# Larger one-hot mark units for the on-chip table lookup: unit boundaries, mark buffer count and scratch size

A Trainium2 kernel in raw Bass, reviewed for correctness before it was run.

## The reference

~~~python
import numpy as np
import jax
import jax.numpy as jnp
def _softmax(x, axis=-1):
    return jax.nn.softmax(x, axis=axis)
def _gelu(x):
    return jax.nn.gelu(x, approximate=True)
def _silu(x):
    return jax.nn.silu(x)
def _sigmoid(x):
    return jax.nn.sigmoid(x)
def _layernorm(x, axis=-1, eps=1e-05):
    m = jnp.mean(x, axis=axis, keepdims=True)
    v = jnp.var(x, axis=axis, keepdims=True)
    return (x - m) / jnp.sqrt(v + eps)
def _scatter_add(tgt, idx, src, axis=0):
    return tgt.at[idx].add(src)
def _segment_sum(src, seg, n):
    return jax.ops.segment_sum(src, seg, n)
kernel_name = 'mk_dlrm_tower_d1_rec_r8_637d7f'
def setup_inputs(seed: int=0):
    np.random.seed(seed)
    _w = jnp.asarray
    def _rec_inputs():
        import jax
        import jax.numpy as jnp
        _tk = jax.random.key(seed)
        dense_ctx = jax.random.normal(jax.random.fold_in(_tk, 190), (512, 16), jnp.float32)
        ids = jnp.stack([jax.random.randint(jax.random.fold_in(_tk, 200 + f), (512,), 0, v, jnp.int32) for f, v in enumerate([1250, 1000, 1000, 1250, 12500, 12500, 1250, 125000, 1000, 12500, 1250, 1250, 1000, 1250, 12500, 1000, 12500, 1000, 1000, 1250, 1250, 12500, 1000, 1000, 1250, 1000, 12500])], axis=1)
        tbl_0 = 0.05 * jax.random.normal(jax.random.fold_in(_tk, 500 + 0), (1250, 128), jnp.float32)
        tbl_1 = 0.05 * jax.random.normal(jax.random.fold_in(_tk, 500 + 1), (1000, 128), jnp.float32)
        tbl_2 = 0.05 * jax.random.normal(jax.random.fold_in(_tk, 500 + 2), (1000, 128), jnp.float32)
        tbl_3 = 0.05 * jax.random.normal(jax.random.fold_in(_tk, 500 + 3), (1250, 128), jnp.float32)
        tbl_4 = 0.05 * jax.random.normal(jax.random.fold_in(_tk, 500 + 4), (12500, 128), jnp.float32)
        tbl_5 = 0.05 * jax.random.normal(jax.random.fold_in(_tk, 500 + 5), (12500, 128), jnp.float32)
        tbl_6 = 0.05 * jax.random.normal(jax.random.fold_in(_tk, 500 + 6), (1250, 128), jnp.float32)
        tbl_7 = 0.05 * jax.random.normal(jax.random.fold_in(_tk, 500 + 7), (125000, 128), jnp.float32)
        tbl_8 = 0.05 * jax.random.normal(jax.random.fold_in(_tk, 500 + 8), (1000, 128), jnp.float32)
        tbl_9 = 0.05 * jax.random.normal(jax.random.fold_in(_tk, 500 + 9), (12500, 128), jnp.float32)
        tbl_10 = 0.05 * jax.random.normal(jax.random.fold_in(_tk, 500 + 10), (1250, 128), jnp.float32)
        tbl_11 = 0.05 * jax.random.normal(jax.random.fold_in(_tk, 500 + 11), (1250, 128), jnp.float32)
        tbl_12 = 0.05 * jax.random.normal(jax.random.fold_in(_tk, 500 + 12), (1000, 128), jnp.float32)
        tbl_13 = 0.05 * jax.random.normal(jax.random.fold_in(_tk, 500 + 13), (1250, 128), jnp.float32)
        tbl_14 = 0.05 * jax.random.normal(jax.random.fold_in(_tk, 500 + 14), (12500, 128), jnp.float32)
        tbl_15 = 0.05 * jax.random.normal(jax.random.fold_in(_tk, 500 + 15), (1000, 128), jnp.float32)
        tbl_16 = 0.05 * jax.random.normal(jax.random.fold_in(_tk, 500 + 16), (12500, 128), jnp.float32)
        tbl_17 = 0.05 * jax.random.normal(jax.random.fold_in(_tk, 500 + 17), (1000, 128), jnp.float32)
        tbl_18 = 0.05 * jax.random.normal(jax.random.fold_in(_tk, 500 + 18), (1000, 128), jnp.float32)
        tbl_19 = 0.05 * jax.random.normal(jax.random.fold_in(_tk, 500 + 19), (1250, 128), jnp.float32)
        tbl_20 = 0.05 * jax.random.normal(jax.random.fold_in(_tk, 500 + 20), (1250, 128), jnp.float32)
        tbl_21 = 0.05 * jax.random.normal(jax.random.fold_in(_tk, 500 + 21), (12500, 128), jnp.float32)
        tbl_22 = 0.05 * jax.random.normal(jax.random.fold_in(_tk, 500 + 22), (1000, 128), jnp.float32)
        tbl_23 = 0.05 * jax.random.normal(jax.random.fold_in(_tk, 500 + 23), (1000, 128), jnp.float32)
        tbl_24 = 0.05 * jax.random.normal(jax.random.fold_in(_tk, 500 + 24), (1250, 128), jnp.float32)
        tbl_25 = 0.05 * jax.random.normal(jax.random.fold_in(_tk, 500 + 25), (1000, 128), jnp.float32)
        tbl_26 = 0.05 * jax.random.normal(jax.random.fold_in(_tk, 500 + 26), (12500, 128), jnp.float32)
        _rk = jax.random.fold_in(_tk, 7)
        W_top1 = 0.0521996 * jax.random.normal(jax.random.fold_in(_tk, 801), (367, 512), jnp.float32)
        W_top2 = 0.0441942 * jax.random.normal(jax.random.fold_in(_tk, 802), (512, 256), jnp.float32)
        W_top3 = 0.0625 * jax.random.normal(jax.random.fold_in(_tk, 803), (256, 1), jnp.float32)
        b_top1 = jnp.zeros((512,), jnp.float32)
        b_top2 = jnp.zeros((256,), jnp.float32)
        return (dense_ctx, ids, tbl_0, tbl_1, tbl_2, tbl_3, tbl_4, tbl_5, tbl_6, tbl_7, tbl_8, tbl_9, tbl_10, tbl_11, tbl_12, tbl_13, tbl_14, tbl_15, tbl_16, tbl_17, tbl_18, tbl_19, tbl_20, tbl_21, tbl_22, tbl_23, tbl_24, tbl_25, tbl_26, W_top1, b_top1, W_top2, b_top2, W_top3)
    dense_ctx, ids, tbl_0, tbl_1, tbl_2, tbl_3, tbl_4, tbl_5, tbl_6, tbl_7, tbl_8, tbl_9, tbl_10, tbl_11, tbl_12, tbl_13, tbl_14, tbl_15, tbl_16, tbl_17, tbl_18, tbl_19, tbl_20, tbl_21, tbl_22, tbl_23, tbl_24, tbl_25, tbl_26, W_top1, b_top1, W_top2, b_top2, W_top3 = _rec_inputs()
    def _L0_rec_setup():
        import jax, jax.numpy as jnp
        import numpy as np
        key = jax.random.key(seed)
        B, F, D = (2048, 27, 128)
        inputs = jax.random.normal(key, (B, F, D), dtype=jnp.float32)
        return {'inputs': inputs, 'num_feas': F}
    _L0_rec_all = _L0_rec_setup()
    _L0_rec_in = {k: v for k, v in _L0_rec_all.items() if k in ()}
    del _L0_rec_all
    return {'dense_ctx': dense_ctx, 'ids': ids, 'tbl_0': tbl_0, 'tbl_1': tbl_1, 'tbl_2': tbl_2, 'tbl_3': tbl_3, 'tbl_4': tbl_4, 'tbl_5': tbl_5, 'tbl_6': tbl_6, 'tbl_7': tbl_7, 'tbl_8': tbl_8, 'tbl_9': tbl_9, 'tbl_10': tbl_10, 'tbl_11': tbl_11, 'tbl_12': tbl_12, 'tbl_13': tbl_13, 'tbl_14': tbl_14, 'tbl_15': tbl_15, 'tbl_16': tbl_16, 'tbl_17': tbl_17, 'tbl_18': tbl_18, 'tbl_19': tbl_19, 'tbl_20': tbl_20, 'tbl_21': tbl_21, 'tbl_22': tbl_22, 'tbl_23': tbl_23, 'tbl_24': tbl_24, 'tbl_25': tbl_25, 'tbl_26': tbl_26, 'W_top1': W_top1, 'b_top1': b_top1, 'W_top2': W_top2, 'b_top2': b_top2, 'W_top3': W_top3}
def reference(dense_ctx, ids, tbl_0, tbl_1, tbl_2, tbl_3, tbl_4, tbl_5, tbl_6, tbl_7, tbl_8, tbl_9, tbl_10, tbl_11, tbl_12, tbl_13, tbl_14, tbl_15, tbl_16, tbl_17, tbl_18, tbl_19, tbl_20, tbl_21, tbl_22, tbl_23, tbl_24, tbl_25, tbl_26, W_top1, b_top1, W_top2, b_top2, W_top3):
    import jax
    import jax.numpy as jnp
    def _L0_rec_ref(inputs, num_feas):
        import jax, jax.numpy as jnp
        import numpy as np
        dot_products = jnp.einsum('bnd,bmd->bnm', inputs, inputs)
        r, c = np.tril_indices(num_feas, k=-1)
        flat_interactions = dot_products[:, c, r]
        return flat_interactions
    e = jnp.stack([tbl_0[ids[:, 0]], tbl_1[ids[:, 1]], tbl_2[ids[:, 2]], tbl_3[ids[:, 3]], tbl_4[ids[:, 4]], tbl_5[ids[:, 5]], tbl_6[ids[:, 6]], tbl_7[ids[:, 7]], tbl_8[ids[:, 8]], tbl_9[ids[:, 9]], tbl_10[ids[:, 10]], tbl_11[ids[:, 11]], tbl_12[ids[:, 12]], tbl_13[ids[:, 13]], tbl_14[ids[:, 14]], tbl_15[ids[:, 15]], tbl_16[ids[:, 16]], tbl_17[ids[:, 17]], tbl_18[ids[:, 18]], tbl_19[ids[:, 19]], tbl_20[ids[:, 20]], tbl_21[ids[:, 21]], tbl_22[ids[:, 22]], tbl_23[ids[:, 23]], tbl_24[ids[:, 24]], tbl_25[ids[:, 25]], tbl_26[ids[:, 26]]], axis=1)
    z = _L0_rec_ref(e, 27)
    z = z.reshape(z.shape[0], -1)
    h = jnp.concatenate([z, dense_ctx], axis=1)
    h = jnp.maximum(h @ W_top1 + b_top1, 0.0)
    h = jnp.maximum(h @ W_top2 + b_top2, 0.0)
    y = h @ W_top3
    return y
_drawn_inputs = setup_inputs
def setup_inputs(seed=0):
    import zlib
    import numpy as np
    out = dict(_drawn_inputs(seed))
    spreads = {'b_top1': (0.0, 0.1), 'b_top2': (0.0, 0.1)}
    factors = {}
    for name, (base, spread) in spreads.items():
        noise = np.random.default_rng([zlib.crc32(name.encode()), seed]).standard_normal(out[name].shape)
        drawn = base * np.exp(spread * noise) if base else spread * noise
        out[name] = jnp.asarray(drawn.astype(out[name].dtype))
    for name, factor in factors.items():
        out[name] = (out[name] * factor).astype(out[name].dtype)
    return out
~~~

## The kernel before

This version passed the check below.

~~~python
from contextlib import ExitStack
import concourse.bass as bass
from concourse import mybir
F32 = mybir.dt.float32
F32R = mybir.dt.float32r
I32 = mybir.dt.int32
ALU = mybir.AluOpType
ACT = mybir.ActivationFunctionType
B, F, D = 512, 27, 128
DENSE, H1, H2 = 16, 512, 256
P = 128
STRIP = 32
BANK = 512
M1, M2 = H1 // P, H2 // P
TILES = [(b, P) for b in range(0, B, P)]
TP = 125
TP_EVEN = TP // 16 * 16
FOUND = [(1, 0, 8), (2, 0, 8), (8, 0, 8), (12, 0, 8), (15, 0, 8), (17, 0, 8), (18, 0, 8), (22, 0, 8), (23, 0,
         8), (25, 0, 8), (0, 128, 10), (3, 128, 10)]
JOBS = [(s0, B - s0) for _, s0, _ in FOUND]
CHUNKS = [c for _, _, c in FOUND]
MOST = max(CHUNKS)
NEEDED = [len([1 for s0, _ in JOBS if s0 <= b0]) for b0, _ in TILES]
MARK_SIZE = 1024
def chunks(n):
    return 1 << (MARK_SIZE // n).bit_length() - 1
UNITS = [(j, c, c + chunks(n)) for j, (_, n) in enumerate(JOBS) for c in range(0, CHUNKS[j], chunks(n))]
def units_of(j):
    return [u for u in UNITS if u[0] == j]
HALF = [units_of(j)[(len(units_of(j)) + 1) // 2][1] for j in range(len(JOBS))]
def chunks_in(j, h):
    return (0, HALF[j]) if h == 0 else (HALF[j], CHUNKS[j])
def units_in(j, h):
    return [u for u in units_of(j) if (u[1] >= HALF[j]) == bool(h)]
BY_ACT = [u for u in UNITS if u[0] >= 1 and u[2] == CHUNKS[u[0]]]
BY_DVE = [u for u in UNITS if u not in BY_ACT]
MB = 8
MARK_BUFS, RAW_BUFS, SPLIT_BUFS, ROW_BUFS = MB, 3, 3, 2
IDS_BANKS, AWAY_BUFS = 3, 2
def through(units, j):
    return len([u for u in units if u[0] <= j])
def lows(j):
    return j + 1
PLACES = [f for f in range(F) if f not in [x for x, _, _ in FOUND]] + [f for f, _, _ in FOUND[::-1]]
def place_of(j):
    return F - 1 - j
N_GATHERED = [F - n for n in NEEDED]
SLOTS = max(N_GATHERED)
AT_ID = [sum(N_GATHERED[:i]) for i in range(len(TILES))]
PER_BANK = BANK // P
F_PITCH = -(-F // PER_BANK) * PER_BANK
GROUPS = [[range(g, min(g + PER_BANK, ng)) for g in range(0, ng, PER_BANK)] for ng in N_GATHERED]
RING_BANKS = 3
K_STEPS = (F - 1) // 2
PAIRS = F * K_STEPS
BLOCKS = -(-(PAIRS + DENSE) // P)
PAIRS_IN = [min(P, PAIRS - c * P) for c in range(BLOCKS)]
K_IN = [min(P, PAIRS + DENSE - c * P) for c in range(BLOCKS)]
DENSE_AT = PAIRS_IN[-1]
EARLY = P // K_STEPS + 1
MIDDLE = 2 * P // K_STEPS + 1
WARM_FIRST = 5
WARM_SECOND = 0
GRAM_PARTS = 4
ORDER = """
find 0 0, find 0 1, find 1 0, find 1 1, turn 0 0, find 2 0, find 2 1, find 3 0, find 3 1, find 4 0
turn 0 1, find 4 1, turn 0 2, find 5 0, turn 0 3, find 5 1, turn 0 4, find 6 0, find 6 1, find 7 0
find 7 1, turn 1 0, find 8 0, find 8 1, find 9 0, turn 1 1, find 9 1, find 10 0, turn 1 2, turn 1 3
find 10 1, gram 0 0, gram 0 1, find 11 0, gram 0 2, gram 0 3, find 11 1, turn 2 0, turn 2 1, gram 1 0
gram 1 1, gram 1 2, pairs 0 0, pairs 0 1, turn 2 2, pairs 0 2, gram 1 3, turn 2 3, l1 0 0, l1 0 1
l1 0 2, l1 0 3, l1 0 4, gram 2 0, gram 2 1, gram 2 2, pairs 1 0, turn 3 0, pairs 1 1, pairs 1 2
l2 0 0, l2 0 1, gram 2 3, l3 0, l1 1 0, turn 3 1, l1 1 1, l1 1 2, l1 1 3, l1 1 4, l2 1 0, pairs 2 0
l2 1 1, pairs 2 1, pairs 2 2, turn 3 2, l3 1, l1 2 0, turn 3 3, l1 2 1, gram 3 0, gram 3 1, l1 2 2
l1 2 3, l1 2 4, gram 3 2, gram 3 3, l2 2 0, l2 2 1, pairs 3 0, pairs 3 1, l3 2, pairs 3 2, l1 3 0
l1 3 1, l1 3 2, l1 3 3, l1 3 4, l2 3 0, l2 3 1, l3 3
"""
def steps():
    words = [w.split() for w in ORDER.replace("\n", ",").split(",") if w.strip()]
    return [(kind, *(int(n) for n in at)) for kind, *at in words]
STEPS = steps()
PACE = """
8 marks_used 1, 10 marks_used 3, 12 marks_used 6, 14 marks_used 8, 16 marks_used 10, 18 marks_used 13
20 marks_used 15, 22 marks_used 18, 24 marks_used 20, 26 turned 4, 28 marks_used 25, 30 marks_used 27
32 marks_used 30, 34 turned 6, 36 marks_used 35, 38 marks_used 38, 40 turned 9, 42 gram_part 2
44 gram_part 3, 46 marks_used 50, 48 gram_part 5, 50 products 2, 52 l1_done 1, 54 gram_part 7, 56 paired 6
58 products 3, 60 l1_done 7
"""
def paces():
    rows = [w.split() for w in PACE.replace("\n", ",").split(",") if w.strip()]
    return {int(gather): (of, int(value)) for gather, of, value in rows}
def takes(step):
    kind, i, *part = step
    if kind == "find":
        return [(kind, i)] if part[0] == 0 else []
    if kind in ("l1", "l2"):
        return [(kind, i, m) for m in range(M1 if kind == "l1" else M2)] if part[0] == 0 else []
    return [] if kind == "gram" else [step]
RING = [use for s in STEPS for use in takes(s)]
MOVED = [s for s in STEPS if s[0] == "turn" or s[0] == "find" and s[2] == 1]
TURNS = [s for s in STEPS if s[0] == "turn"]
def in_ring(moved):
    return RING.index(moved[:2] if moved[0] == "find" else moved)
LAST_OF = [max(e for e, s in enumerate(MOVED)
               if (s[1] <= i if s[0] == "turn" else JOBS[s[1]][0] <= TILES[i][0])) for i in range(len(TILES))]
FIRST_RING = max(in_ring(s) for s in MOVED[:LAST_OF[0] + 1]) + 1
LAST_OF[0] = max(e for e, s in enumerate(MOVED) if in_ring(s) < FIRST_RING)
LATE_RING = len([use for s in STEPS[:STEPS.index(("find", len(JOBS) - 1, 1))] for use in takes(s)])
def ring_at(use):
    e = RING.index(use)
    if e >= LATE_RING:
        at = (e - LATE_RING) % (IDS_BANKS + RING_BANKS)
        return RING_BANKS + 2 + at if at < IDS_BANKS else at - IDS_BANKS
    return e % (RING_BANKS + 2 if e < FIRST_RING else RING_BANKS)
def marks_order():
    made, used, before = 0, 0, []
    for s in STEPS:
        n = min(len(UNITS), used + MARK_BUFS)
        before.append(UNITS[made:n])
        made = max(made, n)
        if s[0] == "find":
            used += len(units_in(s[1], s[2]))
    return before
def build(nc, ids, found_ids, tables, w1, w2, small, denseT, out):
    ctx = ExitStack()
    with ctx:
        def sb(name, shape, dt=F32):
            return ctx.enter_context(nc.sbuf_tensor(name, shape, dt))
        def pb(name, shape):
            return ctx.enter_context(nc.psum_tensor(name, shape, F32))
        def sem(name):
            return ctx.enter_context(nc.semaphore(name))
        ids_sb = sb("ids_sb", [P, sum(N_GATHERED)], I32)
        rows = sb("rows", [P, ROW_BUFS, SLOTS, D])
        rowsT = sb("rowsT", [P, B, F_PITCH])
        rowsT_f = rowsT[:, :, :].rearrange("p b f -> p f b")
        raw = sb("raw", [TP, RAW_BUFS, MOST * D])
        high = sb("high", [TP, SPLIT_BUFS, MOST * D], F32R)
        low = sb("low", [TP, SPLIT_BUFS, MOST * D], F32R)
        fids = sb("fids", [len(FOUND), B], I32)
        fids_r = sb("fids_r", [P, B], F32R)
        pick = sb("pick", [P, len(FOUND)], F32R)
        row_no_i = {c: sb(f"row_no_i{c}", [P, c], I32) for c in sorted(set(CHUNKS))}
        row_no = {c: sb(f"row_no{c}", [P, c]) for c in sorted(set(CHUNKS))}
        away = sb("away", [TP, AWAY_BUFS, MARK_SIZE])
        marks = sb("marks", [TP, MARK_BUFS, MARK_SIZE], F32R)
        gram = sb("gram", [P, F + K_STEPS, STRIP])
        pairs = sb("pairs", [P, F, K_STEPS])
        pairs_flat = pairs[:, :, :].rearrange("p a k -> p (a k)")
        zT = sb("zT", [P, BLOCKS, B])
        w1_sb = sb("w1_sb", [P, BLOCKS, H1])
        w2_sb = sb("w2_sb", [P, M1, H2])
        small_sb = sb("small_sb", [P, M1 + M2 + M2])
        b1_sb, b2_sb, w3_sb = small_sb[:, 0:M1], small_sb[:, M1:M1 + M2], small_sb[:, M1 + M2:]
        h1T = sb("h1T", [P, M1, P])
        h2T = sb("h2T", [P, M2, P])
        y_sb = sb("y_sb", [1, B])
        ident = sb("ident", [P, P])
        still = sb("still", [P, P])
        ring = pb("ring", [P, RING_BANKS, BANK])
        ids_ps = pb("ids_ps", [P, IDS_BANKS, BANK])
        gram_ps = pb("gram_ps", [P, STRIP, STRIP])
        ids_in = sem("ids_in")
        fids_in = sem("fids_in")
        first_half_in = [sem(f"first_half_in{h}") for h in range(2)]
        raw_in = [sem(f"raw_in{r}") for r in range(RAW_BUFS)]
        w1_in = sem("w1_in")
        w2_in = sem("w2_in")
        small_in = sem("small_in")
        dense_in = sem("dense_in")
        still_ready = sem("still_ready")
        ident_zero = sem("ident_zero")
        ident_ready = sem("ident_ready")
        row_no_made = sem("row_no_made")
        row_no_ready = sem("row_no_ready")
        gram_cleared = sem("gram_cleared")
        pick_ready = sem("pick_ready")
        fids_cleared = sem("fids_cleared")
        fids_ready = sem("fids_ready")
        row_in = [[sem(f"row_in{r}_{s}") for s in range(SLOTS)] for r in range(ROW_BUFS)]
        high_ready = sem("high_ready")
        low_ready = sem("low_ready")
        spread = sem("spread")
        first_marked = sem("first_marked")
        marked = sem("marked")
        marked_too = sem("marked_too")
        away_ready = sem("away_ready")
        marks_used = sem("marks_used")
        turned = sem("turned")
        taken = sem("taken")
        products = sem("products")
        gram_part = sem("gram_part")
        regrouped = sem("regrouped")
        repeated = sem("repeated")
        early_ready = sem("early_ready")
        middle_ready = sem("middle_ready")
        late_ready = sem("late_ready")
        paired = sem("paired")
        z_ready = sem("z_ready")
        z_ready_too = sem("z_ready_too")
        l1_done = sem("l1_done")
        h1_ready = sem("h1_ready")
        l2_done = sem("l2_done")
        h2_ready = sem("h2_ready")
        h2_ready_too = sem("h2_ready_too")
        l3_done = sem("l3_done")
        y_ready = sem("y_ready")
        out_done = sem("out_done")
        def ring_bank(use):
            at = ring_at(use)
            if at < RING_BANKS:
                return ring[:, at, :]
            if at >= RING_BANKS + 2:
                return ids_ps[:, at - RING_BANKS - 2, :]
            at = (at - RING_BANKS) * STRIP // 2
            return gram_ps[:, at:at + STRIP // 2, :].rearrange("p g j -> p (g j)")
        def mark_of(unit, c):
            n = JOBS[unit[0]][1]
            return marks[:, UNITS.index(unit) % MARK_BUFS, (c - unit[1]) * n:(c - unit[1] + 1) * n]
        def marks_of(unit):
            j, c0, c1 = unit
            return marks[:, UNITS.index(unit) % MARK_BUFS, 0:(c1 - c0) * JOBS[j][1]].rearrange(
                "p (c b) -> p c b", c=c1 - c0)
        def window(n, a0, a1):
            flat = gram[0:n, :, :].rearrange("p j i -> p (j i)")
            start = flat[:, (a0 + 1) * STRIP + a0:]
            return bass.AP(start.tensor, start.offset,
                           [list(start.ap[0]), [STRIP + 1, a1 - a0], [STRIP, K_STEPS]])
        block = ctx.enter_context(nc.Block())
        @block.sync
        def _(sp):
            sp.dma_start(ids_sb[:, :], ids).then_inc(ids_in, 16)
            for k, (f, _, c) in enumerate(FOUND):
                if k >= RAW_BUFS:
                    sp.wait_ge(low_ready, lows(k - RAW_BUFS))
                    if k == RAW_BUFS:
                        sp.wait_ge(marks_used, len(units_in(0, 0)))
                whole = tables[f].rearrange("(p r) d -> p (r d)", r=c)
                if k == 0:
                    for h in range(2):
                        d0, d1 = (x * D for x in chunks_in(k, h))
                        for p0, p1 in ((0, TP_EVEN), (TP_EVEN, TP)):
                            sp.dma_start(raw[p0:p1, k, d0:d1], whole[p0:p1, d0:d1]).then_inc(first_half_in[h], 16)
                else:
                    for p0, p1 in ((0, TP_EVEN), (TP_EVEN, TP)):
                        sp.dma_start(raw[p0:p1, k % RAW_BUFS, 0:c * D],
                                     whole[p0:p1, :]).then_inc(raw_in[k % RAW_BUFS], 16)
                if k == 1:
                    sp.dma_start(small_sb[:, :], small).then_inc(small_in, 16)
                if k == 4:
                    sp.dma_start(zT[DENSE_AT:DENSE_AT + DENSE, BLOCKS - 1, :], denseT).then_inc(dense_in, 16)
                if 4 <= k < 4 + BLOCKS:
                    c = k - 4
                    whole_16 = K_IN[c] // 16 * 16
                    for p0, p1 in ((0, whole_16), (whole_16, K_IN[c])):
                        if p1 > p0:
                            sp.dma_start(w1_sb[p0:p1, c, :], w1[c * P + p0:c * P + p1, :]).then_inc(w1_in, 16)
                if k == 4 + BLOCKS:
                    sp.dma_start(w2_sb[:, :, :], w2.rearrange("(m p) n -> p m n", p=P)).then_inc(w2_in, 16)
            sp.wait_ge(y_ready, len(TILES))
            sp.dma_start(out, y_sb[:, :]).then_inc(out_done, 16)
            sp.wait_ge(out_done, 16)
        @block.gpsimd
        def _(pool):
            nc.gpsimd.memset(still[:, :], 0.0).then_inc(still_ready, 1)
            nc.gpsimd.memset(ident[:, :], 0.0).then_inc(ident_zero, 1)
            pool.wait_ge(ident_zero, 1)
            nc.gpsimd.affine_select(out=ident[:, :], in_=ident[:, :], compare_op=ALU.not_equal, fill=1.0,
                                    base=0, pattern=[[-1, P]], channel_multiplier=1).then_inc(ident_ready, 1)
            for c in row_no_i:
                nc.gpsimd.iota(row_no_i[c][:, :], pattern=[[1, c]], base=0,
                               channel_multiplier=c).then_inc(row_no_made, 1)
            for i, (_, n) in enumerate(TILES):
                if i == 0:
                    pool.wait_ge(ids_in, 16)
                for s in range(N_GATHERED[i]):
                    if i >= ROW_BUFS and s % PER_BANK == 0:
                        pool.wait_ge(turned, TURNS.index(("turn", i - ROW_BUFS, s // PER_BANK)) + 1)
                    of, value = paces().get(AT_ID[i] + s, ("", 0))
                    if of == "marks_used":
                        pool.wait_ge(marks_used, value)
                    if of == "turned":
                        pool.wait_ge(turned, value)
                    if of == "l1_done":
                        pool.wait_ge(l1_done, value)
                    if of == "paired":
                        pool.wait_ge(paired, value)
                    if of == "gram_part":
                        pool.wait_ge(gram_part, value)
                    if of == "products":
                        pool.wait_ge(products, value)
                    nc.gpsimd.indirect_dma_start(
                        out=rows[0:n, i % ROW_BUFS, s, :], out_offset=None, in_=tables[PLACES[s]],
                        in_offset=bass.IndirectOffsetOnAxis(ap=ids_sb[0:n, AT_ID[i] + s:AT_ID[i] + s + 1], axis=0),
                    ).then_inc(row_in[i % ROW_BUFS][s], 16)
        @block.tensor
        def _(pe):
            def use_ring(use):
                at = RING.index(use)
                held = [x for x in RING[:at] if ring_at(x) == ring_at(use)]
                if held:
                    kind, i, *part = held[-1]
                    if kind == "pairs":
                        wait_z(i, part[0])
                    elif kind == "l1":
                        pe.wait_ge(h1_ready, M1 * i + part[0] + 1)
                    elif kind == "l2":
                        wait_h2(i, part[0])
                    elif kind == "l3":
                        pe.wait_ge(y_ready, i + 1)
                    else:
                        pe.wait_ge(taken, MOVED.index(("find", i, 1) if kind == "find" else held[-1]) + 1)
                return ring_bank(use)
            def wait_z(i, c):
                if c == 1:
                    pe.wait_ge(z_ready_too, i + 1)
                else:
                    pe.wait_ge(z_ready, 2 * i + c // 2 + 1)
            def wait_h2(i, m):
                pe.wait_ge(h2_ready_too if m else h2_ready, i + 1)
            def spread_ids(j):
                b0, n = JOBS[j]
                if j >= IDS_BANKS:
                    pe.wait_ge(marked, through(BY_DVE, j - IDS_BANKS))
                if j - IDS_BANKS >= 1:
                    pe.wait_ge(away_ready, j - IDS_BANKS)
                nc.tensor.matmul(ids_ps[:, j % IDS_BANKS, 0:n], pick[:, j:j + 1].to_broadcast([P, P]), fids_r[:, b0:b0 + n],
                                 start=True, stop=True).then_inc(spread, 1)
            def warm(times, bank):
                for _ in range(times):
                    nc.tensor.matmul(bank[:, 0:P], still[:, :], still[:, :], start=True, stop=True)
            pe.wait_ge(still_ready, 1)
            warm(WARM_FIRST, ring[:, 0, :])
            pe.wait_ge(fids_ready, 1)
            pe.wait_ge(pick_ready, 1)
            for j in range(IDS_BANKS):
                spread_ids(j)
            warm(WARM_SECOND, ring[:, 0, :])
            pe.wait_ge(ident_ready, 1)
            pe.wait_ge(gram_cleared, 1)
            for step in STEPS:
                kind, i = step[:2]
                if kind == "find":
                    _, n = JOBS[i]
                    half = step[2]
                    bank = use_ring(("find", i)) if half == 0 else ring_bank(("find", i))
                    if (i, half) == (0, 0):
                        pe.wait_ge(first_half_in[0], 32)
                    else:
                        pe.wait_ge(low_ready, lows(i))
                    for unit in units_in(i, half):
                        _, c0, c1 = unit
                        if c1 == CHUNKS[i] and i + IDS_BANKS < len(JOBS):
                            spread_ids(i + IDS_BANKS)
                        if unit in BY_ACT:
                            pe.wait_ge(marked_too, BY_ACT.index(unit) + 1)
                        elif unit == UNITS[0]:
                            pe.wait_ge(first_marked, 1)
                        else:
                            pe.wait_ge(marked, BY_DVE.index(unit) + 1)
                        for c in range(c0, c1):
                            if unit == UNITS[0] and c == c0 + 1:
                                pe.wait_ge(marked, 1)
                            if (i, half) == (0, 0):
                                last = nc.tensor.matmul(bank[:, 0:n], raw[:, 0, c * D:(c + 1) * D],
                                                        mark_of(unit, c).bitcast(F32), start=c == 0, stop=False)
                                continue
                            for part in (high, low):
                                last = nc.tensor.matmul(
                                    bank[:, 0:n], part[:, i % SPLIT_BUFS, c * D:(c + 1) * D], mark_of(unit, c),
                                    start=c == 0 and part is high, stop=c == CHUNKS[i] - 1 and part is low)
                        last.then_inc(marks_used, 1)
                elif kind == "turn":
                    n = TILES[i][1]
                    bank = use_ring(step)
                    for m, s in enumerate(GROUPS[i][step[2]]):
                        pe.wait_ge(row_in[i % ROW_BUFS][s], 16 * (i // ROW_BUFS + 1))
                        last = nc.tensor.transpose(bank[:, m * n:(m + 1) * n],
                                                   rows[0:n, i % ROW_BUFS, s, :], ident[0:n, 0:n])
                    last.then_inc(turned, 1)
                elif kind == "gram":
                    b0, n = TILES[i]
                    part = step[2]
                    if part == 0:
                        pe.wait_ge(taken, LAST_OF[i] + 1)
                        if i >= 1:
                            pe.wait_ge(regrouped, 2 * i)
                    for g in range(part * STRIP // GRAM_PARTS, (part + 1) * STRIP // GRAM_PARTS):
                        for s in range(n // STRIP):
                            places = rowsT[:, b0 + s * STRIP + g, 0:F]
                            last = nc.tensor.matmul(gram_ps[s * STRIP:s * STRIP + F, g, 0:F], places, places,
                                                    start=True, stop=True)
                    last.then_inc(products if part == GRAM_PARTS - 1 else gram_part, 1)
                elif kind == "pairs":
                    n = TILES[i][1]
                    bank = use_ring(step)
                    c = step[2]
                    if c == 0:
                        pe.wait_ge(early_ready, i + 1)
                    elif c == 1:
                        pe.wait_ge(middle_ready, i + 1)
                    else:
                        pe.wait_ge(late_ready, i + 1)
                    nc.tensor.transpose(bank[0:PAIRS_IN[c], 0:n], pairs_flat[0:n, c * P:c * P + PAIRS_IN[c]],
                                        ident[0:n, 0:n]).then_inc(paired, 1)
                elif kind == "l1":
                    b0, n = TILES[i]
                    part = step[2]
                    if part == 0:
                        if i == 0:
                            pe.wait_ge(w1_in, 16 * (BLOCKS + 1))
                            pe.wait_ge(dense_in, 16)
                        banks = [use_ring(use) for use in takes(step)]
                        wait_z(i, 0)
                        for m in range(M1):
                            nc.tensor.matmul(banks[m][:, 0:n], w1_sb[0:K_IN[0], 0, m * P:(m + 1) * P],
                                             zT[0:K_IN[0], 0, b0:b0 + n], start=True, stop=False)
                    else:
                        m = part - 1
                        for c in range(1, BLOCKS):
                            if m == 0:
                                wait_z(i, c)
                            last = nc.tensor.matmul(ring_bank(("l1", i, m))[:, 0:n],
                                                    w1_sb[0:K_IN[c], c, m * P:(m + 1) * P],
                                                    zT[0:K_IN[c], c, b0:b0 + n],
                                                    start=False, stop=c == BLOCKS - 1)
                        last.then_inc(l1_done, 1)
                elif kind == "l2":
                    n = TILES[i][1]
                    half = step[2]
                    if i == 0 and half == 0:
                        pe.wait_ge(w2_in, 16)
                    if half == 0:
                        banks = [use_ring(use) for use in takes(step)]
                    else:
                        banks = [ring_bank(("l2", i, m)) for m in range(M2)]
                    for c in range(half * M1 // 2, (half + 1) * M1 // 2):
                        pe.wait_ge(h1_ready, M1 * i + c + 1)
                        for m in range(M2):
                            last = nc.tensor.matmul(banks[m][:, 0:n], w2_sb[:, c, m * P:(m + 1) * P],
                                                    h1T[:, c, 0:n], start=c == 0, stop=c == M1 - 1)
                            if c == M1 - 1:
                                last.then_inc(l2_done, 1)
                elif kind == "l3":
                    n = TILES[i][1]
                    bank = use_ring(step)
                    for c in range(M2):
                        wait_h2(i, c)
                        last = nc.tensor.matmul(bank[0:1, 0:n], w3_sb[:, c:c + 1], h2T[:, c, 0:n],
                                                start=c == 0, stop=c == M2 - 1)
                    last.then_inc(l3_done, 1)
        @block.vector
        def _(dve):
            nc.vector.memset(gram_ps[:, :, :], 0.0).then_inc(gram_cleared, 1)
            nc.vector.memset(fids_r[:, :].bitcast(F32), 0.0).then_inc(fids_cleared, 1)
            dve.wait_ge(ident_ready, 1)
            nc.vector.tensor_copy(pick[:, :], ident[:, 0:len(FOUND)]).then_inc(pick_ready, 1)
            dve.wait_ge(fids_cleared, 1)
            dve.wait_ge(fids_in, 16)
            nc.vector.tensor_copy(fids_r[0:len(FOUND), :], fids[:, :]).then_inc(fids_ready, 1)
            dve.wait_ge(row_no_made, len(row_no))
            for c in row_no:
                nc.vector.tensor_copy(row_no[c][:, :], row_no_i[c][:, :]).then_inc(row_no_ready, 1)
            dve.wait_ge(row_no_ready, len(row_no))
            def subtract(j):
                dve.wait_ge(high_ready, j + 1)
                d0, d1 = (HALF[0] if j == 0 else 0) * D, CHUNKS[j] * D
                nc.vector.tensor_tensor(low[:, j % SPLIT_BUFS, d0:d1], raw[:, j % RAW_BUFS, d0:d1],
                                        high[:, j % SPLIT_BUFS, d0:d1].bitcast(F32),
                                        ALU.subtract).then_inc(low_ready, 1)
            def mark(unit):
                j, c0, c1 = unit
                n = JOBS[j][1]
                u = UNITS.index(unit)
                if c0 == 0:
                    dve.wait_ge(spread, j + 1)
                    if j >= 1:
                        dve.wait_ge(away_ready, j)
                if u >= MARK_BUFS:
                    dve.wait_ge(marks_used, u - MARK_BUFS + 1)
                if u == 0:
                    nc.vector.tensor_tensor(mark_of(unit, 0), ids_ps[0:TP, 0, 0:n],
                                            row_no[CHUNKS[j]][0:TP, 0:1].to_broadcast([TP, n]),
                                            ALU.is_equal).then_inc(first_marked, 1)
                    c0 = 1
                which = row_no[CHUNKS[j]][0:TP, c0:c1].rearrange("p (c o) -> p c o", o=1)
                index = ids_ps[0:TP, j % IDS_BANKS, 0:n].rearrange("p (o b) -> p o b", o=1)
                nc.vector.tensor_tensor(marks_of(unit)[:, c0 - c1:, :], index.to_broadcast([TP, c1 - c0, n]),
                                        which.to_broadcast([TP, c1 - c0, n]), ALU.is_equal).then_inc(marked, 1)
                if u != 0 and c0 == (HALF[0] if j == 0 else 0):
                    subtract(j)
            for step, units in zip(STEPS, marks_order()):
                kind, i, *more = step
                for unit in units:
                    if unit in BY_DVE:
                        mark(unit)
                if kind == "gram" and more[0] == GRAM_PARTS - 1:
                    n = TILES[i][1]
                    dve.wait_ge(products, i + 1)
                    if i >= 1:
                        dve.wait_ge(late_ready, i)
                        dve.wait_ge(paired, BLOCKS * i)
                    for j0, j1 in ((0, K_STEPS), (K_STEPS, F)):
                        nc.vector.transpose(gram[0:n, j0:j1, :], gram_ps[0:n, :, j0:j1].rearrange("p s j -> p j s"),
                                            ).then_inc(regrouped, 1)
                    dve.wait_ge(regrouped, 2 * i + 2)
                    nc.vector.tensor_copy(pairs[0:n, 0:EARLY, :], window(n, 0, EARLY)).then_inc(early_ready, 1)
                    dve.wait_ge(repeated, i + 1)
                    nc.vector.tensor_copy(pairs[0:n, EARLY:MIDDLE, :],
                                          window(n, EARLY, MIDDLE)).then_inc(middle_ready, 1)
                elif kind == "pairs":
                    b0, n = TILES[i]
                    c = more[0]
                    if c != 1:
                        dve.wait_ge(paired, BLOCKS * i + c + 1)
                        nc.vector.tensor_copy(zT[0:PAIRS_IN[c], c, b0:b0 + n],
                                              ring_bank(step)[0:PAIRS_IN[c], 0:n]).then_inc(z_ready, 1)
                elif kind == "l2" and more[0] == 1:
                    n = TILES[i][1]
                    if i == 0:
                        dve.wait_ge(small_in, 16)
                    dve.wait_ge(l2_done, M2 * i + 2)
                    nc.vector.tensor_scalar(h2T[:, 1, 0:n], ring_bank(("l2", i, 1))[:, 0:n], b2_sb[:, 1:2], 0.0,
                                            ALU.add, ALU.max).then_inc(h2_ready_too, 1)
        @block.scalar
        def _(act):
            nc.scalar.dma_start(fids[:, :], found_ids).then_inc(fids_in, 16)
            act.wait_ge(ident_ready, 1)
            nc.scalar.activation(h2T[:, 0, 0:1], ident[:, 0:1], ACT.Abs)
            def split(k):
                if k >= RAW_BUFS:
                    act.wait_ge(raw_in[k % RAW_BUFS], 32 * (k // RAW_BUFS + (k % RAW_BUFS > 0)))
                else:
                    act.wait_ge(raw_in[k], 32)
                if k >= SPLIT_BUFS:
                    act.wait_ge(marks_used, through(UNITS, k - SPLIT_BUFS))
                nc.scalar.copy(high[:, k % SPLIT_BUFS, 0:CHUNKS[k] * D],
                               raw[:, k % RAW_BUFS, 0:CHUNKS[k] * D]).then_inc(high_ready, 1)
            def distances(unit):
                j, c0, c1 = unit
                n = JOBS[j][1]
                if j == 1:
                    act.wait_ge(row_no_ready, len(row_no))
                act.wait_ge(spread, j + 1)
                if j - AWAY_BUFS >= 1:
                    act.wait_ge(marked_too, j - AWAY_BUFS)
                for c in range(c0, c1):
                    last = nc.scalar.activation(away[:, j % AWAY_BUFS, (c - c0) * n:(c - c0 + 1) * n],
                                                ids_ps[0:TP, j % IDS_BANKS, 0:n],
                                                ACT.Abs, bias=row_no[CHUNKS[j]][0:TP, c:c + 1], scale=-1.0)
                last.then_inc(away_ready, 1)
            def mark(unit):
                j, c0, c1 = unit
                n = JOBS[j][1]
                u = UNITS.index(unit)
                act.wait_ge(away_ready, j)
                if u >= MARK_BUFS:
                    act.wait_ge(marks_used, u - MARK_BUFS + 1)
                nc.scalar.activation(marks[:, u % MARK_BUFS, 0:(c1 - c0) * n],
                                     away[:, j % AWAY_BUFS, 0:(c1 - c0) * n], ACT.Relu, bias=1.0, scale=-1.0).then_inc(marked_too, 1)
            distances(BY_ACT[0])
            act.wait_ge(first_half_in[1], 32)
            nc.scalar.copy(high[:, 0, HALF[0] * D:CHUNKS[0] * D],
                           raw[:, 0, HALF[0] * D:CHUNKS[0] * D]).then_inc(high_ready, 1)
            mark(BY_ACT[0])
            distances(BY_ACT[1])
            turns = 0
            for step, units in zip(STEPS, marks_order()):
                kind, i = step[:2]
                for unit in units:
                    if unit[1] == 0 and unit[0] + 1 < SPLIT_BUFS:
                        split(unit[0] + 1)
                if kind == "find" and step[2] == 1:
                    b0, n = JOBS[i]
                    if i + 3 < len(JOBS):
                        distances(BY_ACT[i + 2])
                    act.wait_ge(marks_used, through(UNITS, i))
                    nc.scalar.copy(rowsT_f[:, place_of(i), b0:b0 + n],
                                   ring_bank(("find", i))[:, 0:n]).then_inc(taken, 1)
                    if i + 2 < len(JOBS):
                        mark(BY_ACT[i + 1])
                    if i + SPLIT_BUFS < len(JOBS):
                        split(i + SPLIT_BUFS)
                elif kind == "turn":
                    b0, n = TILES[i]
                    group = GROUPS[i][step[2]]
                    turns += 1
                    act.wait_ge(turned, turns)
                    src = ring_bank(step)[:, 0:len(group) * n]
                    nc.scalar.copy(rowsT[:, b0:b0 + n, group[0]:group[-1] + 1],
                                   src.rearrange("p (f b) -> p b f", b=n)).then_inc(taken, 1)
                elif kind == "gram" and step[2] == GRAM_PARTS - 1:
                    n = TILES[i][1]
                    act.wait_ge(regrouped, 2 * i + 1)
                    nc.scalar.copy(gram[0:n, F:F + K_STEPS, K_STEPS:F],
                                   gram[0:n, 0:K_STEPS, K_STEPS:F]).then_inc(repeated, 1)
                    act.wait_ge(repeated, i + 1)
                    act.wait_ge(regrouped, 2 * i + 2)
                    nc.scalar.copy(pairs[0:n, MIDDLE:F, :], window(n, MIDDLE, F)).then_inc(late_ready, 1)
                elif kind == "pairs" and step[2] == 1:
                    b0, n = TILES[i]
                    act.wait_ge(paired, BLOCKS * i + 2)
                    nc.scalar.copy(zT[0:PAIRS_IN[1], 1, b0:b0 + n],
                                   ring_bank(step)[0:PAIRS_IN[1], 0:n]).then_inc(z_ready_too, 1)
                elif kind == "l1" and step[2] > 0:
                    n = TILES[i][1]
                    m = step[2] - 1
                    if i == 0 and m == 0:
                        act.wait_ge(small_in, 16)
                    act.wait_ge(l1_done, M1 * i + m + 1)
                    nc.scalar.activation(h1T[:, m, 0:n], ring_bank(("l1", i, m))[:, 0:n], ACT.Relu,
                                         bias=b1_sb[:, m:m + 1]).then_inc(h1_ready, 1)
                elif kind == "l2" and step[2] == 1:
                    n = TILES[i][1]
                    act.wait_ge(l2_done, M2 * i + 1)
                    nc.scalar.activation(h2T[:, 0, 0:n], ring_bank(("l2", i, 0))[:, 0:n], ACT.Relu,
                                         bias=b2_sb[:, 0:1]).then_inc(h2_ready, 1)
                elif kind == "l3":
                    b0, n = TILES[i]
                    act.wait_ge(l3_done, i + 1)
                    nc.scalar.copy(y_sb[0:1, b0:b0 + n], ring_bank(step)[0:1, 0:n]).then_inc(y_ready, 1)
def kernel(**inputs):
    import concourse.bacc as bacc
    import numpy as np
    from concourse.bass_utils import run_bass_kernel_spmd
    order = []
    for a in range(F):
        for k in range(1, K_STEPS + 1):
            low, high = sorted((PLACES[a], PLACES[(a + k) % F]))
            order.append(high * (high - 1) // 2 + low)
    order += range(PAIRS, PAIRS + DENSE)
    ids = np.asarray(inputs["ids"])
    w1 = np.asarray(inputs["W_top1"])
    b1, b2, w3 = (np.asarray(inputs[n]) for n in ("b_top1", "b_top2", "W_top3"))
    arrays = {
        "ids": np.concatenate([ids[b0:b0 + n, PLACES[:ng]] for (b0, n), ng in zip(TILES, N_GATHERED)], axis=1),
        "found_ids": np.ascontiguousarray(ids[:, [f for f, _, _ in FOUND]].T),
        **{f"tbl_{f}": np.asarray(inputs[f"tbl_{f}"]) for f in range(F)},
        "w1": np.ascontiguousarray(w1[order]),
        "w2": np.asarray(inputs["W_top2"]),
        "small": np.concatenate([x.reshape(-1, P).T for x in (b1, b2, w3)], axis=1),
        "denseT": np.ascontiguousarray(np.asarray(inputs["dense_ctx"]).T),
    }
    nc = bacc.Bacc("TRN2", target_bir_lowering=False, num_devices=1)
    at = {n: nc.dram_tensor(n, a.shape, mybir.dt.from_np(a.dtype), kind="ExternalInput").ap()
          for n, a in arrays.items()}
    out = nc.dram_tensor("y", (1, B), F32, kind="ExternalOutput").ap()
    build(nc, at["ids"], at["found_ids"], [at[f"tbl_{f}"] for f in range(F)],
          at["w1"], at["w2"], at["small"], at["denseT"], out)
    result = run_bass_kernel_spmd(nc, [arrays], core_ids=[0])
    return result.results[0]["y"].reshape(B, 1)
~~~

## The change

The table lookups done on TensorE compare spread ids with row numbers to build one-hot marks, one unit at a time. The change widens a unit from 1024 to 1536 elements, so every job after the first needs three units: 3+3+2 chunks at 512 ids, or 4+4+2 at 384. Job 0 keeps units of two chunks so that it starts early. Fewer, larger VectorE instructions should spread the fixed cost per instruction. The mark ring drops from eight buffers to six to pay for the space, and `away` keeps its old size because ScalarE still handles only the last two chunks of a job.

~~~diff
--- before.py
+++ after.py
@@ -20,12 +20,13 @@
 JOBS = [(s0, B - s0) for _, s0, _ in FOUND]
 CHUNKS = [c for _, _, c in FOUND]
 MOST = max(CHUNKS)
 NEEDED = [len([1 for s0, _ in JOBS if s0 <= b0]) for b0, _ in TILES]
-MARK_SIZE = 1024
-def chunks(n):
-    return 1 << (MARK_SIZE // n).bit_length() - 1
-UNITS = [(j, c, c + chunks(n)) for j, (_, n) in enumerate(JOBS) for c in range(0, CHUNKS[j], chunks(n))]
+MARK_SIZE, AWAY_SIZE = 1536, 1024
+def edges(j):
+    step = 2 if j == 0 else MARK_SIZE // JOBS[j][1]
+    return [*range(0, CHUNKS[j], step), CHUNKS[j]]
+UNITS = [(j, c0, c1) for j in range(len(JOBS)) for c0, c1 in zip(edges(j), edges(j)[1:])]
 def units_of(j):
     return [u for u in UNITS if u[0] == j]
 HALF = [units_of(j)[(len(units_of(j)) + 1) // 2][1] for j in range(len(JOBS))]
 def chunks_in(j, h):
@@ -33,9 +34,9 @@
 def units_in(j, h):
     return [u for u in units_of(j) if (u[1] >= HALF[j]) == bool(h)]
 BY_ACT = [u for u in UNITS if u[0] >= 1 and u[2] == CHUNKS[u[0]]]
 BY_DVE = [u for u in UNITS if u not in BY_ACT]
-MB = 8
+MB = 6
 MARK_BUFS, RAW_BUFS, SPLIT_BUFS, ROW_BUFS = MB, 3, 3, 2
 IDS_BANKS, AWAY_BUFS = 3, 2
 def through(units, j):
     return len([u for u in units if u[0] <= j])
@@ -140,9 +141,9 @@
         fids_r = sb("fids_r", [P, B], F32R)
         pick = sb("pick", [P, len(FOUND)], F32R)
         row_no_i = {c: sb(f"row_no_i{c}", [P, c], I32) for c in sorted(set(CHUNKS))}
         row_no = {c: sb(f"row_no{c}", [P, c]) for c in sorted(set(CHUNKS))}
-        away = sb("away", [TP, AWAY_BUFS, MARK_SIZE])
+        away = sb("away", [TP, AWAY_BUFS, AWAY_SIZE])
         marks = sb("marks", [TP, MARK_BUFS, MARK_SIZE], F32R)
         gram = sb("gram", [P, F + K_STEPS, STRIP])
         pairs = sb("pairs", [P, F, K_STEPS])
         pairs_flat = pairs[:, :, :].rearrange("p a k -> p (a k)")
~~~

## The check

The check is the build for the chip, then a run in the instruction-level simulator with its race detector on. The run must end, and the outputs must be finite and agree with the reference within bounds. The ways it can end:

A. it passes
B. a data race: two accesses to the same memory (SBUF, PSUM or DRAM) that nothing orders, a PSUM bank conflict among them
C. a semaphore race: a wait that different increments can meet, or an increment or clear that is not ordered with a wait and can change what the wait sees
D. deadlock or hang: instructions wait on each other for ever, whether the build finds the cycle, the simulator stops, or the run times out
E. NaN or inf turns up in an output or on the way
F. wrong values: finite, but they differ from the reference by more than the check allows
G. a read of memory that was never written or still holds another tile's data, or an access out of bounds
H. the build refuses the kernel: no space, an operand or instruction that the hardware rules do not allow, or a check of the builder such as low-precision accumulation
I. the chip stops the program with an error

## The review, before the run

**Units.** `edges(0)` gives [0,2,4,6,8]. Jobs 1–9 give [0,3,6,8], and jobs 10–11 give [0,4,8,10]. That is 4 + 27 + 6 = 37 units, where the old code had 40 + 10 = 50. `BY_ACT` has 11 units and `BY_DVE` has 26. `HALF` is 4 for job 0, 6 for jobs 1–9 and 8 for jobs 10–11.

**Shapes and space.** 3·512 and 4·384 both equal 1536, so `marks_of` fits. ScalarE's last units are 1024 or 768 wide, so they fit `AWAY_SIZE`. `marks` grows from 32 KiB to 36 KiB per partition. All SBUF tensors sum to about 199.5 kB per partition, under the roughly 208 KiB the Trainium skill's SBUF page gives as usable. PSUM is unchanged at 3 + 3 + 2 banks.

**Mark ring.** Both writers wait `marks_used, u - MARK_BUFS + 1` before reusing slot `u % 6`. PE waits on `marked`, `marked_too` or `first_marked` before reading. That is safe.

**New wait in ScalarE's prologue.** `mark(BY_ACT[0])` is now u = 6 ≥ 6, so it waits for `marks_used` ≥ 1 before `split(1)`. PE's first unit needs only VectorE's u = 0 and `first_half_in[0]`, so this resolves. `subtract(1)` then gets its `high_ready` 2.

**Steady state.** Before `find i 1`, VectorE marks units 3i+7 and 3i+8, which needs `marks_used` ≥ 3i+3. PE has reached that count after `find i 0`. `spread` for job i+2 came in `find i-1 1`, as did ScalarE's `distances` and `split` for that job. There is no cycle.

**ids_ps.** `spread_ids` waits `marked` for `through(BY_DVE, j - IDS_BANKS)`, which is derived from `UNITS`, and `away_ready` for `j - IDS_BANKS`, a job number that fits because ScalarE raises `away_ready` once per job from job 1 on. Late ring use of these banks follows PE's waits on every mark. That is safe.

**split, subtract and raw.** Their `marks_used` waits use `through(UNITS, …)` and `units_in`, so these follow the new unit list; the waits on `low_ready` (`lows`), `high_ready` and `raw_in` go by job, and the jobs are unchanged. Chunk order and start/stop flags still cover each job exactly once, so the numerics are unchanged.

**PACE.** This table holds absolute semaphore values, and the change does not touch it. `marks_used` is raised once per unit by `last.then_inc(marks_used, 1)`, so its final value is now 37. The table still contains `38 marks_used 38` and `46 marks_used 50`. The 50 is exactly the old unit total.

`N_GATHERED` is [17,15,15,15] and `AT_ID` is [0,17,32,47], so gather 38 is tile 2, s = 6. There Pool executes `pool.wait_ge(marks_used, value)` with value 38.

The earlier entries can all be met:
- Gathers up to 16 need at most 10, and `turn 0 4` comes after job 5, when the count is 19.
- Gathers 18–24 need at most 20. `turn 1 0` and `turn 1 1` come after counts of 25 and 30.
- Gathers 28 and 30 need 25 and 27, and the count is 33 after `find 10 0`.
- Gather 32 needs 30 and gather 36 needs 35. The count is 36 after `find 11 0` and 37 after `find 11 1`.

Gather 38 can never pass. No unit remains after `find 11 1`, so the count stops at 37. Pool issues in order, so gathers 38 to 61 are never sent.

PE reaches `turn 2 1`, whose slots are 4–7, and waits `row_in[0][6]` ≥ 32. That semaphore stays at 16 from tile 0. PE stops there, ScalarE waits on `turned`, VectorE waits for later products, and sync waits for `y_ready` ≥ 4. Tile 2 is never finished and `out` is never written.

Nothing found earlier in the run breaks ordering, so the stall is the first failure. `PACE` deserves the least trust: it is the one consumer of `marks_used` that is not computed from `UNITS`.

Chances: A 2%, B 2%, C 1%, D 91%, E 0.5%, F 1%, G 0.5%, H 2%, I 0%.

Forecast: D

## The result

The version deadlocked.

~~~text
DeadlockException: Deadlock detected!
simulate(): machine quiescent with 15 timeline(s) still parked — deadlock:
  core 0 I-1600: parked on SemWait { wait: SyncWait { sync_type: semaphore, id: 171, ant_name: Some("paired"), wait_mode: sem_ge_imm, wait_value: Some(1), wait_reg: None }, receive_overhead_ns: 7 }
  core 0 I-1602: parked on DeviceAcquire { device: Engine { engine: DVE, component: WAIT_STAGE }, role: OTHER, parts: DeviceParts { mask: 65535, mode: 0 } }
  core 0 I-1605: parked on DeviceAcquire { device: Engine { engine: DVE, component: WAIT_STAGE }, role: OTHER, parts: DeviceParts { mask: 65535, mode: 0 } }
  core 0 I-1815: parked on SemWait { wait: SyncWait { sync_type: semaphore, id: 162, ant_name: Some("turned"), wait_mode: sem_ge_imm, wait_value: Some(11), wait_reg: None }, receive_overhead_ns: 8 }
  core 0 I-1817: parked on DeviceAcquire { device: Engine { engine: Activation, component: WAIT_STAGE }, role: OTHER, parts: DeviceParts { mask: 65535, mode: 0 } }
  core 0 I-1819: parked on DeviceAcquire { device: Engine { engine: Activation, component: WAIT_STAGE }, role: OTHER, parts: DeviceParts { mask: 65535, mode: 0 } }
  core 0 I-1821: parked on DeviceAcquire { device: Engine { engine: Activation, component: WAIT_STAGE }, role: OTHER, parts: DeviceParts { mask: 65535, mode: 0 } }
  core 0 I-1823: parked on DeviceAcquire { device: Engine { engine: Activation, component: WAIT_STAGE }, role: OTHER, parts: DeviceParts { mask: 65535, mode: 0 } }
  core 0 I-243: parked on SemWait { wait: SyncWait { sync_type: semaphore, id: 161, ant_name: Some("marks_used"), wait_mode: sem_ge_imm, wait_value: Some(38), wait_reg: None }, receive_overhead_ns: 8 }
  core 0 I-852: parked on DeviceAcquire { device: Engine { engine: PE, component: WAIT_STAGE }, role: OTHER, parts: DeviceParts { mask: 65535, mode: 0 } }
  core 0 I-852: parked on SemWait { wait: SyncWait { sync_type: semaphore, id: 126, ant_name: Some("row_in0_6"), wait_mode: sem_ge_imm, wait_value: Some(32), wait_reg: None }, receive_overhead_ns: 29 }
  core 0 I-854: parked on DeviceAcquire { device: Engine { engine: PE, component: WAIT_STAGE }, role: OTHER, parts: DeviceParts { mask: 65535, mode: 0 } }
  core 0 I-856: parked on DeviceAcquire { device: Engine { engine: PE, component: WAIT_STAGE }, role: OTHER, parts: DeviceParts { mask: 65535, mode: 0 } }
  core 0 I-97: parked on SemWait { wait: SyncWait { sync_type: semaphore, id: 180, ant_name: Some("y_ready"), wait_mode: sem_ge_imm, wait_value: Some(4), wait_reg: None }, receive_overhead_ns: 0 }
[cut]
~~~

## Why

**The fault.** The change alters how many mark units there are, while a table of absolute semaphore values in `PACE` stays as it was.

PE raises `marks_used` exactly once per unit, at `last.then_inc(marks_used, 1)`, and nothing else raises it. Its final value is therefore `len(UNITS)`.

- Before the change every unit had two chunks. Jobs 0–9 gave 4 units each and jobs 10–11 gave 5 each: 40 + 10 = 50.
- After it, `edges(0)` gives 4 units, jobs 1–9 give 3 each and jobs 10–11 give 3 each: 4 + 27 + 6 = 37.

`PACE` still holds `38 marks_used 38` and `46 marks_used 50`. Both could be met with 50 units, the second only by the very last one. With 37 units neither can.

**Order of events.** `N_GATHERED` is [17, 15, 15, 15], so `AT_ID` is [0, 17, 32, 47] and gather 38 is tile 2, slot 6. Before issuing it, Pool runs `pool.wait_ge(marks_used, value)` with 38. The message shows this as `marks_used` with `wait_value: Some(38)`.

On PE, `find 11 1` comes before `turn 2 0` and `turn 2 1` in `ORDER`, so all 37 increments lie before those turns. PE passes `turn 2 0` and takes up `turn 2 1`, the eleventh turn (5 for tile 0, 4 for tile 1, then two). That step reads slots 4 to 7. It waits for slot 6 of row buffer 0 to reach 16 · (2 // 2 + 1) = 32, which is the message's `row_in0_6` with 32. Only gather 38 can bring that value.

This is not a cycle. PE waits for Pool, and Pool waits for an increment that no instruction contains. The other engines follow:

- ScalarE is parked on `turned` 11, the turn PE cannot finish.
- VectorE is parked on `paired` 1, because `pairs 0 0` comes after `turn 2 1` in PE's order.
- Sync is parked on `y_ready` 4.

**What plays no part.** `MB = 6` and `AWAY_SIZE` do not enter the sum. With eight buffers the unit list would still have 37 entries. The cause is the new `edges` and `UNITS`, taken together with the unchanged `PACE`.

**Repair.** No repair is shown. The smallest is to lower both entries to 37 or less, not run. The old 38 fell at the second unit of job 9, where `find 9 0` ends. The count there is now 28 + 2 = 30. The old 50 was the end of `find 11 1`, now 37. So `38 marks_used 30` and `46 marks_used 37` keep the old positions.

Changing only the first would leave gather 46 waiting for 50, and `turn 2 3` would stop in its place.

These waits pace the gathers. Reuse of `rows` is guarded separately by the wait on `turned` at each group, so by the code lower values take away no protection.

**Not settled.** The run stopped before tile 2 was complete, so nothing shows whether the rest of the version passes. Whether the other `marks_used` entries, all of which can be met, still pace the gathers well is a question of speed that no run here answers.

## On a chip

It would also hang on a chip: the wait compares `marks_used` with 38, and the program contains only 37 increments, whatever the timing. This rests on the code's own counts; the Trainium skill's page "Debugging Trainium Hangs" names unsatisfiable semaphore waits among the usual causes of a kernel hang.

## The review in hindsight

The review named the fault and the letter. The deciding step was to compute the new final value, "so its final value is now 37", and then to hold the `marks_used` entries of `PACE` against it rather than only the waits derived from `UNITS`. The predicted chain matches the message at Pool (`marks_used` 38), PE (`row_in0_6` at 32), ScalarE on `turned` and sync on `y_ready`.

One detail is wrong: "VectorE waits for later products". The message shows it parked on `paired` 1. In `ORDER`, `pairs 0 0` comes after `turn 2 1` but before `gram 1 3`, so VectorE meets `dve.wait_ge(paired, BLOCKS * i + c + 1)` before any further wait on `products`. The forecast does not depend on it.

The review also did not say that the entry for gather 46 would hang by itself if only the one for gather 38 were corrected.

## What to carry to other kernels

When a change alters how many times a semaphore is raised, recount its final value and compare it with every wait on it, above all waits whose values are written as literals. Waits computed from the work list change with it, though they too have to be checked; a hand-written table does not change. On a semaphore that is only ever raised, a wait above the final count stops its queue for good even though no cycle exists, and the engines that report waiting may be several steps away from it. Check every entry of such a table, since correcting the first one that blocks can leave another behind it.
